# A change to a kernel

A Trainium2 kernel in raw Bass. Each change is traced through the code before it is run; then its result is given, and at the end why.

## The inputs

From the reference program:

~~~python
kernel_name = 'mk_sandwich_d1_jaxref_r8_8b87e7'
~~~

The reference program's inputs, by name, type and shape:

~~~text
L0_attn_hidden_states: float32 [2, 512, 512]
L0_attn_Wq_a: float32 [512, 192]
L0_attn_q_a_ln_w: float32 [192]
L0_attn_Wq_b: float32 [192, 6144]
L0_attn_Wkv_a: float32 [512, 128]
L0_attn_kv_a_ln_w: float32 [64]
L0_attn_Wkv_b: float32 [64, 8192]
L0_attn_Wo: float32 [4096, 512]
L0_ffn_w1q: float32 [1376, 128]
L0_ffn_a1: float32 [2, 512]
L0_ffn_b1: float32 [1376, 2]
L0_ffn_w3q: float32 [1376, 128]
L0_ffn_a3: float32 [2, 512]
L0_ffn_b3: float32 [1376, 2]
L0_ffn_w2q: float32 [512, 344]
L0_ffn_a2: float32 [2, 1376]
L0_ffn_b2: float32 [512, 2]
~~~

## The kernel

This version passes the check below. Parts that the changes do not touch are left out, as marked.

~~~python
import concourse.bass as bass
from concourse import mybir
import numpy as np
F32 = mybir.dt.float32
F32R = mybir.dt.float32r
ALU = mybir.AluOpType
ACT = mybir.ActivationFunctionType
AX = mybir.AxisListType
P = 128
BATCH, SEQ, D = 2, 512, 512
TOK = BATCH * SEQ
TB = TOK // P
QB = SEQ // P
DC = D // P
H, PAIRS = 32, 16
RQ, RKV = 192, 64
NOPE, ROPE, VD = 128, 64, 128
HR = ROPE // 2
LAT = RQ + RKV + ROPE
SCALE = float(NOPE + ROPE) ** -0.5
LN_EPS, RMS_EPS = 1e-5, 1e-6
BIG = 3.0e38
XB = 5
GATE, UP = (5, 6, 0), (7, 2, 1)
YB = (4, 5, 6)
TQ = (XB, 4)
UNITS = 2 * QB
RING = (0, 1, 2, 0, 1, 2, 0, 1, 2, 0, 1, 2, 0, 1, 2, 1)
BACK = [next(d for d in range(1, 17) if RING[k - d] == RING[k]) for k in range(16)]
PU = BATCH * UNITS
WARM = 18
EARLY = {4: ((0, 7, 0),), 5: ((1, 7, 1),), 6: ((2, 7, 2),), 7: ((3, 7, 3), (4, 6, 0)), 10: ((5, 2, 0),)}
NE = 6
WHIGH = PAIRS - 2
HID, RANK = 1376, 2
FOLD = 4
W2C = HID // FOLD
RT = (W2C + P - 1) // P
RROWS = [min(P, W2C - P * r) for r in range(RT)]
SQA_COLS = 2 * 2 * P + 2 * RKV
SQ_COLS = SQA_COLS + 2 * 2 * ROPE
WT0 = 3
SV_COLS = 2 * RKV + 2 * D
LORA_SCALE = 0.5
HALVES = (slice(0, D // 2), slice(D // 2, D))
CST_BYTES = 4 * (3 * SEQ + 8)
class Semaphores(dict):
    __getattr__ = dict.__getitem__
class Map:
    def __init__(self, nc, start, end):
        self.nc, self.at, self.end = nc, start, end
    def take(self, name, shape, dt=F32):
        t = self.nc.alloc_sbuf_tensor_at(name, shape, dt, offset=self.at)
        self.at += (4 * int(np.prod(shape[1:])) + 31) // 32 * 32
        assert self.at <= self.end, (name, self.at, self.end)
        return t
def build(nc, x_d, wa_d, lnw_d, cst_d, kcs_d, sq_d, sv_d, w13_d, bs_d, a13_d, a2_d, w2_d, b2_d, out_d):
    rinv_d = nc.dram_tensor("rinv_scratch", [2, 2, QB, P], F32, kind="Internal").ap()
    wvo_d = nc.dram_tensor("wvo_scratch", [PAIRS, P, D], F32, kind="Internal").ap()
# ... lines 60 to 79 left out
    w2 = att.take("w2", [P, 2, P], F32R)
    kt_hi = att.take("kt_hi", [P, TOK], F32R)
    kt_lo = att.take("kt_lo", [P, TOK], F32R)
    kvn = att.take("kvn", [P, TB, P])
    sv_at = att.at
    sv = att.take("sv", [P, SV_COLS])
    qt_hi = att.take("qt_hi", [P, BATCH, 2, SEQ], F32R)
    qt_lo = att.take("qt_lo", [P, BATCH, 2, SEQ], F32R)
    small = att.take("small", [P, 64])
    qrot = att.take("qrot", [P, 2, SEQ])
    qswp = att.take("qswp", [P, 2, SEQ])
    ss = att.take("ss", [P, 3, SEQ])
    pr = att.take("pr", [P, 4, SEQ])
    rsb = att.take("rsb", [P, 2, SEQ])
    att.at += 32
    pt = att.take("pt", [P, 2, 2, QB, SEQ])
    r16 = qswp[0:4 * QB, 0, 0:P]
    sve = Map(nc, att.at - 4 * 4 * QB * SEQ, att.at).take("sve", [P, NE, SV_COLS])
    pair = Map(nc, att.at + 4 * BATCH * P, att.at + 4 * (BATCH * P + 2 * D + QB * SEQ))
    vs = pair.take("vs", [P, D])
    early = [pr[:, j, :] for j in range(4)] + [ss[:, 2, :], vs[:, :]]
    negmax = small[:, 0:8]
    rsum = small[:, 8:40]
    rinv = small[:, 40:56]
    fir = Map(nc, start + 4 * P + 32 + CST_BYTES, late)
    xa = fir.take("xa", [P, TB, D])
    xn = fir.take("xn", [P, TB, D])
    xt_hi = fir.take("xt_hi", [P, 4, DC, P], F32R)
    xt_lo = fir.take("xt_lo", [P, 4, DC, P], F32R)
    qn = fir.take("qn", [P, TB, 2 * P])
    fi2 = Map(nc, att.at, top)
    kt1 = fi2.take("kt1", [P, BATCH, P])
    wa = fi2.take("wa", [P, DC, LAT])
    wa_hi = fi2.take("wa_hi", [P, DC, LAT], F32R)
    wa_lo = fi2.take("wa_lo", [P, DC, LAT], F32R)
    lnw = fi2.take("lnw", [P, RQ + RKV])
    kcs = fi2.take("kcs", [P, QB, 2, ROPE])
    kra = fir.take("kra", [P, TB, ROPE])
    krb = fir.take("krb", [P, TB, ROPE])
    sqj = fir.take("sqj", [P, 2, RQ])
    st1 = fi2.take("st1", [P, TB, 16])
    wt = fi2.take("wt", [P, 2 * P])
    sqa1 = fi2.take("sqa1", [P, SQA_COLS])
    sqa = (sqa0, sqa1)
# ... lines 124 to 162 left out
    wd = ff3.take("wd", [P, RT, D])
    wd_hi = ff3.take("wd_hi", [P, RT, D], F32R)
    wd_lo = ff3.take("wd_lo", [P, RT, D], F32R)
    z2 = ff3.take("z2", [P, 2, D])
    yo = ff3.take("yo", [P, 2, D])
    st3 = ff3.take("st3", [P, 2, 16])
    st4 = ff3.take("st4", [P, 2, 6])
    bank = [nc.alloc_psum_tensor(f"bank{i}", [P, 512], F32) for i in range(8)]
    def weight(q, part):
        if q in (6, 7):
            return wv2[:, q - 6, part, :]
        return wv[:, (13, 12, 11, 10, 9, 8, None, None, 3, 2, 1, 0, 7, 6, 5, 4)[q], part, :]
    def absorbed(w):
        return bank[6 if isinstance(w, int) and w == 0 else XB]
    def sums(p):
        return rsum[:, 4 * QB * (p % 2):4 * QB * (p % 2 + 1)]
    def sum_of(p, k):
        return sums(p)[:, UNITS + k:UNITS + k + 1] if k < UNITS else sums(p + 1)[:, k - UNITS:k - UNITS + 1]
    def o_bank(b):
        return bank[4] if b else bank[XB]
    def y_bank(t, j=0):
        return bank[UP[0] if j else YB[t % 3]]
    def product(t):
        return t % 2 if t else 6
    def sems(phase, words):
        return Semaphores((n, nc.alloc_semaphore(f"{phase}_{n}")) for n in words.split())
    f = sems("first", """eps_set table_set stats_made_raw ident_zero ident_made wa_in lnw_in cst_in kcs_in stats_made std_made rstd_made xn_made
        x_turned xt_hi_made xt_split wa_hi_made wa_split lat_made squares_summed std_rms_made rstd_rms_made
        q_scaled q_doubled qn_made krot_parts kvn_made kt1_made qk_turned qk_hi_made qk_split""")
    rope = lambda k: sqr[:, :].rearrange("p (k h n) -> p k h n", k=2, h=2)[:, k]
    sve_in = [nc.alloc_semaphore(f"sve_in{j}") for j in range(NE)]
    early_out = [nc.alloc_semaphore(f"early_out{j}") for j in range(NE)]
    x_in = [nc.alloc_semaphore(f"x_in{t}") for t in range(TB)]
    a = sems("attention", """sqa_in0 sqa_in1 sqr_in sv_in wt_made wt_moved wq_made wq_hi_made wq_split rope_hi_made rope_lo_made rope_split q_made q_rotated pe_added qt_hi_made qt_split
        s_made s_masked exp_made p_turned p_moved o_made rinv_made r_made r_moved r_out r_in o_scaled
        wvo_made wvo_moved wvo_out""")
    c = sems("projection", """xn2_made wv_in0 wv_in1 wv_in2 wv_copied wv_hi_made wv_split o_hi_made o_split o_used x1_first x1_in w13_in bs_in a13_in
        dve_step std1_made z_made std2_made half_made fold_made dots_raw dots_made lt_zero y_turned xt2_moved lp_hi_made lp_split""")
    g = sems("forward", """wd_in b2_in a2_in w_hi_made w_split xf_hi_made xf_split bs_hi_made bs_split bs_fixed wd_hi_made wd_split
        gate_made up_made silu_made gu_made la_made fold_added fs_hi_made fs_split l2_hi_made l2_split
        b2_hi_made b2_lo_made b2_split y_made moments_raw moments_made std_made rstd_made shift_made z_made out_made
# ... lines 204 to 207 left out
    with block:
        @block.sync
        def _(sp):
# ... lines 211 to 221 left out
            sp.dma_start(sqa1[:, :], sq_d[1][:, 0:SQA_COLS]).then_inc(a.sqa_in1, 16)
            for j in range(NE):
                sp.dma_start(sve[:, j, :], sv_d[j]).then_inc(sve_in[j], 16)
            sp.dma_start(sv[:, :], sv_d[NE]).then_inc(a.sv_in, 16)
            def send_r(p):
                n = 1 if p == PAIRS else 2
                sp.wait_ge(a.r_moved, p + 1)
                sp.dma_start(rinv_d[0:n].rearrange("s h i q -> (s h i) q"), r16[0:n * UNITS]).then_inc(a.r_out, 16)
                sp.wait_ge(a.r_out, 16 * (p + 1))
                for h in range(2):
                    sp.dma_start(rsb[RKV * h:RKV * (h + 1), 0:n, :],
                                 rinv_d[0:n, h].rearrange("s i q -> s (i q)").unsqueeze(0).to_broadcast([RKV, n, SEQ]))\
                      .then_inc(a.r_in, 16)
            def load_rope(w):
                sp.wait_ge(a.rope_split, w)
                sp.dma_start(sqr[:, :], sq_d[w][:, SQA_COLS:]).then_inc(a.sqr_in, 16)
            def load_factors(w):
                if w - 2 < WT0:
                    sp.wait_ge(a.wq_made, w - 1)
                else:
                    sp.wait_ge(a.wt_made, w - 2 - WT0 + 1)
                sp.dma_start(sqa[w % 2][:, :], sq_d[w][:, 0:SQA_COLS]).then_inc((a.sqa_in0, a.sqa_in1)[w % 2], 16)
            def load_sv(p):
                sp.wait_ge(a.wvo_made, p)
                sp.dma_start(sv[:, :], sv_d[p]).then_inc(a.sv_in, 16)
            def store_wvo(p):
                sp.wait_ge(a.wvo_moved, p + 1)
                sp.dma_start(wvo_d[p], vs[:, :]).then_inc(a.wvo_out, 16)
            for j in range(NE):
                if j == 2:
                    load_rope(1)
                    load_factors(2)
                sp.wait_ge(a.wvo_moved, j + 1)
                sp.dma_start(wvo_d[j], early[j]).then_inc(early_out[j], 16)
            for p in range(PAIRS - 1):
                if p + 2 < PAIRS:
                    load_rope(p + 2)
                if p + 3 < PAIRS:
                    load_factors(p + 3)
                send_r(p)
                if p + NE + 1 < PAIRS:
                    load_sv(p + NE + 1)
                if p + NE < PAIRS:
                    store_wvo(p + NE)
            sp.wait_ge(a.q_made, 4 * PAIRS)
            for k in range(PAIRS // 2):
                if k == 3:
                    send_r(PAIRS - 1)
                if k >= 3:
                    sp.wait_ge(c.wv_split, 2 * (k - 2))
                if k == PAIRS // 2 - 1:
                    sp.wait_ge(a.wvo_out, 16 * (PAIRS - NE))
                    for out in early_out:
                        sp.wait_ge(out, 16)
                sp.dma_start(wv_raw[:, k % 3, :, :], wvo_d[2 * k:2 * k + 2].rearrange("a p n -> p a n"))\
                  .then_inc((c.wv_in0, c.wv_in1, c.wv_in2)[k % 3], 16)
            send_r(PAIRS)
            sp.wait_ge(a.o_made, 2 * PAIRS)
            sp.dma_start(x1[:, 0:2, :], xb[0:2].rearrange("t p d -> p t d")).then_inc(c.x1_first, 16)
            sp.wait_ge(c.wv_split, PAIRS)
# ... lines 282 to 300 left out
        def _(pool):
# ... lines 302 to 309 left out
            def add_rotated(gi, h):
                pool.wait_ge(a.q_rotated, gi + 1)
                nc.gpsimd.tensor_tensor(qrot[RKV:P, h, :], qrot[RKV:P, h, :], qswp[RKV:P, h, :], ALU.add)\
                  .then_inc(a.pe_added, 1)
            def query_lo(gi, b, h, added):
                pool.wait_ge(a.pe_added, added)
                pool.wait_ge(a.qt_hi_made, gi + 1)
                nc.gpsimd.tensor_tensor(qt_lo[:, b, h, P:SEQ], qrot[:, h, P:SEQ], qt_hi[:, b, h, P:SEQ].bitcast(F32), ALU.subtract)\
                  .then_inc(a.qt_split, 1)
            def rope_lo(w):
                pool.wait_ge(a.rope_hi_made, w + 1)
                nc.gpsimd.tensor_tensor(w1_lo[:, :, RKV:P], rope(0), w1_hi[:, :, RKV:P].bitcast(F32), ALU.subtract)\
                  .then_inc(a.rope_lo_made, 1)
                pool.wait_ge(a.rope_lo_made, w + 1)
                nc.gpsimd.tensor_tensor(w2[64:P, :, RKV:P], rope(1)[64:P], w2[64:P, :, RKV:P].bitcast(F32), ALU.subtract)\
                  .then_inc(a.rope_split, 1)
                pool.wait_ge(a.rope_split, w + 1)
            def body(p, last=False):
                for b in (1,) if last else (1, 0):
                    for h in range(2):
                        gi = 4 * p + (2 if b else 4) + h
                        pool.wait_ge(a.qt_split, gi)
                        add_rotated(gi, h)
                        if b and h == 0 and not last:
                            pool.wait_ge(a.pe_added, gi + 1)
                            rope_lo(p + 1)
                        query_lo(gi, b, h, gi + 1)
# ... lines 337 to 376 left out
                        q = (r + 1) % RT
                        pool.wait_ge(g.wd_hi_made, 1)
                        nc.gpsimd.tensor_tensor(wd_lo[:, q, :], wd[:, q, :], wd_hi[:, q, :].bitcast(F32), ALU.subtract)\
                          .then_inc(g.wd_split, 1)
        @block.scalar
        def _(act):
            def lat_view(t):
                return bank[2 + t % 2]
            def weights_hi(w, first=False):
                act.wait_ge(a.wq_made, w + 1)
                act.wait_ge(a.sqr_in, 16 * (w + 1))
                if not first:
                    act.wait_ge(a.q_made, 4 * w)
                pv = absorbed(w)[:, 0:4 * RKV].rearrange("p (k h n) -> p k h n", k=2, h=2)
                nc.scalar.activation(w1_hi[:, :, RKV:P], rope(0), ACT.Copy)
                nc.scalar.activation(w2[:, :, RKV:P], rope(1), ACT.Copy).then_inc(a.rope_hi_made, 1)
                nc.scalar.activation(w1_hi[:, :, 0:RKV], pv[:, 0], ACT.Copy)
                nc.scalar.activation(w2[:, :, 0:RKV], pv[:, 1], ACT.Copy).then_inc(a.wq_hi_made, 1)
            def move_factors(w):
                act.wait_ge(a.wt_made, w - WT0 + 1)
                nc.scalar.activation(wt[:, :], bank[6][:, 0:2 * P], ACT.Copy).then_inc(a.wt_moved, 1)
            def query_hi(gi, b, h, s_done=None):
                act.wait_ge(a.pe_added, gi + 1)
                if s_done is not None:
                    act.wait_ge(a.s_made, s_done)
                nc.scalar.activation(qt_hi[:, b, h, P:SEQ], qrot[:, h, P:SEQ], ACT.Copy).then_inc(a.qt_hi_made, 1)
            def exponent(U, k, s_first=False, old=None):
                n = P * (k % QB + 1)
                act.wait_ge(a.s_masked, U + 1)
                if not s_first:
                    act.wait_ge(a.p_turned, U - 3)
                if old is not None:
                    act.wait_ge(a.rinv_made, old)
                nc.scalar.activation(pr[:, k % 4, 0:n], ss[:, RING[k], 0:n], ACT.Exp, bias=negmax[:, k % 8:k % 8 + 1],
                                     scale=-1.0, accum_out=sum_of(U // PU, k)).then_inc(a.exp_made, 1)
            def move_p(U, k, old=None):
                i, h, b = k % QB, k // QB % 2, k // UNITS
                act.wait_ge(a.p_turned, U + 1)
                if old is not None:
                    act.wait_ge(a.o_made, old)
                nc.scalar.activation(pt[:, b, h, 0:i + 1, i * P:(i + 1) * P],
                                     bank[2 + k % 2][:, 0:(i + 1) * P].rearrange("p (j q) -> p j q", q=P),
                                     ACT.Copy).then_inc(a.p_moved, 1)
            def move_r(p):
                n = UNITS if p == PAIRS else 2 * UNITS
                act.wait_ge(a.r_made, p + 1)
                if p < PAIRS:
                    act.wait_ge(a.p_turned, PU * p + UNITS + 1)
                if p:
                    act.wait_ge(a.o_scaled, 2 * p - 1)
                nc.scalar.activation(r16[0:n], bank[2][0:n, 3 * P:], ACT.Copy).then_inc(a.r_moved, 1)
            def split_weights(q):
                act.wait_ge((c.wv_in0, c.wv_in1, c.wv_in2)[q // 2 % 3], 16 * (q // 6 + 1))
                nc.scalar.activation(weight(q, 0), wv_raw[:, q // 2 % 3, q % 2, :], ACT.Copy)\
                  .then_inc(c.wv_hi_made, 1)
            def split_output(t, hh):
                if t:
                    act.wait_ge(c.o_used, 2 * t + hh - 1)
                if hh:
                    act.wait_ge(a.o_scaled, 2 * PAIRS - (1 if t < QB else 0))
                nc.scalar.activation(o_s[:, hh, 0, :, :], ot[:, t, 8 * hh:8 * hh + 8, :], ACT.Copy)\
                  .then_inc(c.o_hi_made, 1)
            def lora_hi(u):
                act.wait_ge(c.y_turned, u + 1)
                nc.scalar.activation(lx[:, u * P:(u + 1) * P], bank[4][:, 0:P], ACT.Copy,
                                     scale=cst[:, 3 * SEQ:3 * SEQ + 1]).then_inc(c.lp_hi_made, 1)
            def second_deviation(u):
                act.wait_ge(c.dve_step, 9 * u + 7)
                nc.scalar.activation(st2[:, 8:9], st2[:, 7:8], ACT.Sqrt, bias=eps_ln).then_inc(c.std2_made, 1)
            def normalise_sum(u):
                act.wait_ge(c.dve_step, 9 * u + 9)
                if u:
                    act.wait_ge(c.dots_made, u)
                    act.wait_ge(c.fold_made, u)
                nc.scalar.activation(xn2[:, :], x1[:, u, :], ACT.Identity, scale=st2[:, 11:12],
                                     bias=st2[:, 12:13]).then_inc(c.xn2_made, 1)
            def move_turned(u):
                act.wait_ge(c.y_turned, u + 1)
                nc.scalar.activation(xft[:, u * P:(u + 1) * P], bank[4][:, P:2 * P], ACT.Copy).then_inc(c.xt2_moved, 1)
            def body(p, first=False, last=False):
                for k in range(PU):
                    if last and k == 6:
                        split_output(0, 0)
                    if last and k in (13, 14):
                        split_weights(k - 7)
                    if k == UNITS:
                        move_r(p)
                    move_p(PU * p + k, k, 2 * p - 1 + k // UNITS if k % UNITS == 0 and not first else None)
                    n = k + 2
                    if n < PU:
                        exponent(PU * p + n, n, first and n < 4, p if n == UNITS and not first else None)
                    elif not last:
                        exponent(PU * p + n, n - PU, False, p if n == PU and not first else None)
                    if k == (2 if first else 1) and not last:
                        weights_hi(p + 1)
                    if k == 2 and WT0 <= p + 2 < PAIRS:
                        move_factors(p + 2)
                    if k in ((2, 4) if first else (1, 4)):
                        h = k // 4
                        query_hi(4 * p + 2 + h, 1, h, None if first else PU * (p - 1) + UNITS + QB * (h + 1))
                    if k in (9, 12) and not last:
                        h = k // 12
                        query_hi(4 * p + 4 + h, 0, h, PU * p + QB * (h + 1))
                    if k == 10 and p + NE < PAIRS:
                        act.wait_ge(a.wvo_made, p + NE + 1)
                        if first:
                            act.wait_ge(early_out[NE - 1], 16)
                        else:
                            act.wait_ge(a.wvo_out, 16 * p)
                        nc.scalar.activation(vs[:, :], bank[6][:, :], ACT.Copy).then_inc(a.wvo_moved, 1)
            act.wait_ge(f.eps_set, 1)
            nc.scalar.activation(eps[:, 2:3], eps_ln, ACT.Sqrt).then_inc(f.table_set, 1)
            def deviation(t):
                act.wait_ge(f.stats_made, t + 1)
                nc.scalar.activation(st1[:, t, 8:9], st1[:, t, 7:8], ACT.Sqrt, bias=eps_ln).then_inc(f.std_made, 1)
            def move_early(t):
                for j, b, _ in EARLY[t]:
                    act.wait_ge(a.wvo_made, j + 1)
                    nc.scalar.activation(early[j], bank[b][:, :], ACT.Copy).then_inc(a.wvo_moved, 1)
            def turned_hi(u):
                act.wait_ge(f.x_turned, u + 1)
                if u >= 4:
                    act.wait_ge(f.lat_made, u - 3)
                nc.scalar.activation(xt_hi[:, u % 4, :, :], bank[u % 2][:, :].rearrange("p (c n) -> p c n", c=DC),
                                     ACT.Copy).then_inc(f.xt_hi_made, 1)
            deviation(0)
            for t in range(TB + 4):
# ... lines 504 to 517 left out
                if 0 <= t - 4 < TB:
# ... lines 519 to 521 left out
                    if u % QB == 0:
                        nc.scalar.activation(kt1[:, u // QB, :], tq[:, 2 * P:3 * P], ACT.Copy).then_inc(f.kt1_made, 1)
                    nc.scalar.activation(ql_hi[:, :, u * P:(u + 1) * P],
                                         tq[:, 0:2 * P].rearrange("p (c n) -> p c n", c=2), ACT.Copy)
                    nc.scalar.activation(kt_hi[:, u * P:(u + 1) * P], tq[:, 2 * P:3 * P], ACT.Copy)\
                      .then_inc(f.qk_hi_made, 1)
                if t == 0:
                    act.wait_ge(f.wa_in, 16)
                    for k in range(DC):
                        if k == 2:
                            turned_hi(0)
                        nc.scalar.activation(wa_hi[:, k, :], wa[:, k, :], ACT.Copy).then_inc(f.wa_hi_made, 1)
                if t + 1 < TB:
                    deviation(t + 1)
# ... lines 536 to 561 left out
            for t in range(TB + 1):
# ... lines 563 to 583 left out
                if t in (3, 4):
                    nc.scalar.activation(w13_hi[:, t - 3, :], w13[:, t - 3, :], ACT.Copy).then_inc(g.w_hi_made, 1)
                if t == 2:
                    act.wait_ge(c.o_split, 2)
                    act.wait_ge(c.bs_in, 16)
                    nc.scalar.activation(bs_s[:, :], bs[:, :], ACT.Copy, scale=cst[:, 3 * SEQ + 5:3 * SEQ + 6]).then_inc(g.bs_hi_made, 1)
                if t == 3:
                    act.wait_ge(g.b2_in, 16)
                    nc.scalar.activation(b2_s[:, :], b2[:, :], ACT.Copy).then_inc(g.b2_hi_made, 1)
                if t == 5:
                    act.wait_ge(c.o_split, 10)
                    act.wait_ge(c.xt2_moved, QB)
                    nc.scalar.activation(xf_hi[:, 0:SEQ], xft[:, 0:SEQ], ACT.Copy).then_inc(g.xf_hi_made, 1)
            def down_hi(hf, r):
                n = RROWS[r]
                act.wait_ge(g.fold_added, 3 * (3 * hf + r + 1))
                nc.scalar.activation(fs_hi[0:n, hf, r, :], fs[0:n, hf, r, :], ACT.Copy).then_inc(g.fs_hi_made, 1)
            def lora_down_hi(hf):
                act.wait_ge(g.la_made, RT * (hf + 1))
                nc.scalar.activation(l2[:, hf, :], bank[3][:, :], ACT.Copy, scale=LORA_SCALE).then_inc(g.l2_hi_made, 1)
            for hf in range(2):
                for n in range(12):
# ... lines 606 to 618 left out
                    if G == 9:
                        move_turned(TB - 1)
                        lora_hi(TB - 1)
                        act.wait_ge(c.xt2_moved, TB)
                        nc.scalar.activation(xf_hi[:, SEQ:TOK], xft[:, SEQ:TOK], ACT.Copy).then_inc(g.xf_hi_made, 1)
                    if G == 12:
                        act.wait_ge(g.wd_in, 16)
                        nc.scalar.activation(wd_hi[:, :, :], wd[:, :, :], ACT.Copy).then_inc(g.wd_hi_made, 1)
                    if n in (7, 11):
                        down_hi(hf, n // FOLD - 1)
# ... lines 629 to 643 left out
        def _(dve):
            def weights_lo(w):
                dve.wait_ge(a.wq_hi_made, w + 1)
                pv = absorbed(w)[:, 0:4 * RKV].rearrange("p (k h n) -> p k h n", k=2, h=2)
                nc.vector.tensor_tensor(w1_lo[:, :, 0:RKV], pv[:, 0], w1_hi[:, :, 0:RKV].bitcast(F32), ALU.subtract)
                nc.vector.tensor_tensor(w2[64:P, :, 0:RKV], pv[64:P, 1], w2[64:P, :, 0:RKV].bitcast(F32), ALU.subtract)\
                  .then_inc(a.wq_split, 1)
            def rotate_swapped(gi, h, first=False):
                dve.wait_ge(a.q_made, gi + 1)
                if not first:
                    dve.wait_ge(a.pe_added, gi - 1)
                G = bank[6 + h]
                nc.vector.tensor_tensor(qswp[64:96, h, :], G[96:128, :], sin1[96:128, :], ALU.mult)
                nc.vector.tensor_tensor(qswp[96:128, h, :], G[64:96, :], sin1[64:96, :], ALU.mult)
            def rotate_own(gi, h, first=False):
                if not first:
                    dve.wait_ge(a.qt_split, gi - 1)
                    dve.wait_ge(a.s_made, QB * (gi - 2) + 1)
                nc.vector.tensor_tensor(qrot[:, h, :], bank[6 + h][:, :], cos1, ALU.mult).then_inc(a.q_rotated, 1)
            def mask_and_max(U, k, first=False):
                n = P * (k % QB + 1)
                dve.wait_ge(a.s_made, U + 1)
                if BACK[k] == 2 and not first:
                    dve.wait_ge(a.exp_made, U - 1)
                nc.vector.tensor_tensor_reduce(out=ss[:, RING[k], 0:n], in0=bank[k % 2][:, 0:n], in1=mask[:, SEQ - n:SEQ],
                                               scale=-SCALE, scalar=3.4e38, op0=ALU.add, op1=ALU.min,
                                               accum_out=negmax[:, k % 8:k % 8 + 1]).then_inc(a.s_masked, 1)
            def invert(p):
                n = UNITS if p == PAIRS else 2 * UNITS
                dve.wait_ge(a.exp_made, PU * p + n - UNITS if p < PAIRS else PU * PAIRS)
                if p:
                    dve.wait_ge(a.r_made, p)
                nc.vector.reciprocal(rinv[:, 0:n], sums(p)[:, 0:n]).then_inc(a.rinv_made, 1)
            def scale_o(p, b):
                dve.wait_ge(a.r_in, 32 * (p + b + 1))
                dve.wait_ge(a.o_made, 2 * p + b + 1)
                nc.vector.tensor_tensor(ot[:, b * QB:(b + 1) * QB, p, :],
                                        o_bank(b)[:, :].rearrange("p (t n) -> p t n", t=QB),
                                        rsb[:, 1 - b, :].rearrange("p (t n) -> p t n", t=QB), ALU.mult).then_inc(a.o_scaled, 1)
            def split_weights(q):
                raw = wv_raw[:, q // 2 % 3, q % 2, :]
                if q < 6:
                    dve.wait_ge((c.wv_in0, c.wv_in1, c.wv_in2)[q // 2], 16)
                    nc.vector.tensor_copy(weight(q, 0), raw).then_inc(c.wv_copied, 1)
                    dve.wait_ge(c.wv_copied, q + 1)
                else:
                    dve.wait_ge(c.wv_hi_made, q - 5)
                nc.vector.tensor_tensor(weight(q, 1), raw, weight(q, 0).bitcast(F32), ALU.subtract)\
                  .then_inc(c.wv_split, 1)
            def split_output(t, hh):
                dve.wait_ge(c.o_hi_made, 2 * t + hh + 1)
                nc.vector.tensor_tensor(o_s[:, hh, 1, :, :], ot[:, t, 8 * hh:8 * hh + 8, :],
                                        o_s[:, hh, 0, :, :].bitcast(F32), ALU.subtract).then_inc(c.o_split, 1)
            def lora_lo(u):
                dve.wait_ge(c.lp_hi_made, u + 1)
                nc.vector.scalar_tensor_tensor(lx[:, u * P:(u + 1) * P], bank[4][:, 0:P], cst[:, 3 * SEQ + 1:3 * SEQ + 2],
                                               lx[:, u * P:(u + 1) * P].bitcast(F32), ALU.mult, ALU.add)\
                  .then_inc(c.lp_split, 1)
            def body(p, first=False, last=False):
                for k in range(PU):
                    n = k + 2
                    if n < PU or not last:
                        mask_and_max(PU * p + n, n % PU)
                    if k == 7:
                        invert(p)
# ... lines 709 to 712 left out
                    if last and k >= 8:
                        split_weights(k - 8)
                    b, r, gi = (1, k, 4 * p + 2) if k < UNITS else (0, k - UNITS, 4 * p + 4)
                    if k < UNITS or not last:
                        if first and k in (1, 2):
                            rotate_swapped(gi + k - 1, k - 1)
# ... lines 719 to 733 left out
                    if k == (13 if first else 14):
                        scale_o(p, 0)
            nc.vector.memset(sums(0)[:, 0:UNITS], 1.0)
            nc.vector.memset(eps_ln, LN_EPS)
            nc.vector.memset(eps_rms, RMS_EPS).then_inc(f.eps_set, 1)
            def moments(t):
                dve.wait_ge(x_in[t], 16)
                nc.vector.bn_stats(st1[:, t, 0:6], xa[:, t, :]).then_inc(f.stats_made_raw, 1)
                dve.wait_ge(f.stats_made_raw, t + 1)
                nc.vector.bn_aggr(st1[:, t, 6:8], st1[:, t, 0:6]).then_inc(f.stats_made, 1)
            def normalise(t):
                dve.wait_ge(f.std_made, t + 1)
                nc.vector.reciprocal(st1[:, t, 9:10], st1[:, t, 8:9]).then_inc(f.rstd_made, 1)
                dve.wait_ge(f.rstd_made, t + 1)
                nc.vector.tensor_scalar(xn[:, t, :], xa[:, t, :], st1[:, t, 6:7], st1[:, t, 9:10],
                                        ALU.subtract, ALU.mult).then_inc(f.xn_made, 1)
            def turned_lo(u):
                dve.wait_ge(f.xt_hi_made, u + 1)
                nc.vector.tensor_tensor(xt_lo[:, u % 4, :, :], bank[u % 2][:, :].rearrange("p (c n) -> p c n", c=DC),
                                        xt_hi[:, u % 4, :, :].bitcast(F32), ALU.subtract).then_inc(f.xt_split, 1)
# ... lines 754 to 812 left out
            def step(ins, sem):
                steps[0] += 1
                ins.then_inc(sem, 1)
                dve.wait_ge(sem, steps[0])
            def statistics(st, src, sem):
                step(nc.vector.bn_stats(st[:, 0:6], src), sem)
                step(nc.vector.bn_aggr(st[:, 6:8], st[:, 0:6]), sem)
            def second_scale(u):
                dve.wait_ge(c.std2_made, u + 1)
                step(nc.vector.reciprocal(st2[:, 11:12], st2[:, 8:9]), c.dve_step)
                step(nc.vector.tensor_scalar(st2[:, 12:13], st2[:, 6:7], st2[:, 11:12], -1.0, ALU.mult, ALU.mult),
                     c.dve_step)
            def fold_sum(u):
                dve.wait_ge(c.xn2_made, u + 1)
                if u >= 2:
                    dve.wait_ge(c.y_turned, u - 1)
                nc.vector.tensor_reduce(fold[:, u % 2, :], xn2[:, :].rearrange("p (c n) -> p n c", c=DC), AX.X, ALU.add)\
                  .then_inc(c.fold_made, 1)
# ... lines 831 to 847 left out
            def split_gate(n):
                r, k = n // FOLD, n % FOLD
                cols = slice(k * W2C + r * P, k * W2C + r * P + RROWS[r])
                dve.wait_ge(g.w_hi_made, 2)
                nc.vector.tensor_tensor(w13_lo[:, :, cols], w13[:, :, cols], w13_hi[:, :, cols].bitcast(F32),
                                        ALU.subtract).then_inc(g.w_split, 1)
# ... lines 854 to 858 left out
            for t in range(TB + 1):
# ... lines 860 to 893 left out
                if t == 4:
# ... lines 895 to 898 left out
                    dve.wait_ge(g.b2_lo_made, 1)
                    nc.vector.tensor_scalar(b2_s[:, :], b2[:, :], cst[:, 3 * SEQ + 4:3 * SEQ + 5], None, ALU.mult)\
                      .then_inc(g.b2_split, 1)
                if t == 3:
# ... lines 903 to 909 left out
            def down_lo(hf, r):
                n = RROWS[r]
                dve.wait_ge(g.fs_hi_made, 3 * hf + r + 1)
                nc.vector.tensor_tensor(fs_lo[0:n, hf, r, :], fs[0:n, hf, r, :], fs_hi[0:n, hf, r, :].bitcast(F32),
                                        ALU.subtract).then_inc(g.fs_split, 1)
            def lora_down_lo(hf):
                dve.wait_ge(g.l2_hi_made, hf + 1)
                nc.vector.scalar_tensor_tensor(l2[:, hf, :], bank[3][:, :], cst[:, 3 * SEQ + 2:3 * SEQ + 3],
                                               l2[:, hf, :].bitcast(F32), ALU.mult, ALU.subtract).then_inc(g.l2_split, 1)
# ... lines 919 to 954 left out
            def add_sum(u, j=0):
                cols = HALVES[j] if u == TB - 1 else slice(0, D)
                if j == 0:
                    dve.wait_ge(g.z_made, u + 1)
                if u >= 2:
                    dve.wait_ge((g.out_sent0, g.out_sent1)[u % 2], 16 * (u // 2))
                nc.vector.tensor_tensor(yo[:, u % 2, cols], x1[:, u, cols], z2[:, u % 2, cols], ALU.add)\
                  .then_inc(g.out_made, 1)
# ... lines 963 to 986 left out
            add_sum(TB - 1, 1)
            add_sum(TB - 1, 0)
        @block.tensor
        def _(pe):
            def three(out, w_hi, w_lo, x_hi, x_lo, start, stop):
                nc.tensor.matmul(out, w_hi, x_hi, start=start, stop=False)
                nc.tensor.matmul(out, w_hi, x_lo, start=False, stop=False)
                return nc.tensor.matmul(out, w_lo, x_hi, start=False, stop=stop)
            def absorb_query(w):
                factors = sqa[w % 2]
                pe.wait_ge((a.sqa_in0, a.sqa_in1)[w % 2], 16 * (w // 2 + 1))
                for k in range(2):
                    for h in range(2):
                        last = nc.tensor.matmul(absorbed(w)[:, (2 * k + h) * RKV:(2 * k + h + 1) * RKV],
                                                factors[:, (2 * h + k) * P:(2 * h + k + 1) * P],
                                                factors[:, 4 * P + h * RKV:4 * P + (h + 1) * RKV], start=True, stop=True)
                last.then_inc(a.wq_made, 1)
            def multiply_factors(w):
                factors = sqa[w % 2]
                pe.wait_ge((a.sqa_in0, a.sqa_in1)[w % 2], 16 * (w // 2 + 1))
                pe.wait_ge(a.q_rotated, 4 * w - 5)
                for h in range(2):
                    last = nc.tensor.matmul(bank[6][RKV * h:RKV * (h + 1), 0:2 * P],
                                            factors[:, 4 * P + h * RKV:4 * P + (h + 1) * RKV],
                                            factors[:, 2 * h * P:2 * (h + 1) * P], start=True, stop=True)
                last.then_inc(a.wt_made, 1)
            def turn_factors(w):
                pe.wait_ge(a.wt_moved, w - WT0 + 1)
                nc.tensor.transpose(absorbed(w)[:, 0:P], wt[:, 0:P], ident[:, :])
                nc.tensor.transpose(absorbed(w)[:, P:2 * P], wt[:, P:2 * P], ident[:, :]).then_inc(a.wq_made, 1)
            def query(gi, b, h, w=None, first=False):
                if w is not None:
                    pe.wait_ge(a.wq_split, w + 1)
                    pe.wait_ge(a.rope_split, w + 1)
                if not first:
                    pe.wait_ge(a.q_rotated, gi - 1)
                out, tok = bank[6 + h][:, :], slice(b * SEQ, (b + 1) * SEQ)
                three(out, w1_hi[:, h, :], w1_lo[:, h, :], ql_hi[:, 0, tok], ql_lo[:, 0, tok], True, False)
                nc.tensor.matmul(out, w2[:, h, :], ql_hi[:, 1, tok], start=False, stop=False)
                nc.tensor.matmul(out, w2[:, h, :], ql_lo[:, 1, tok], start=False, stop=True).then_inc(a.q_made, 1)
            def scores(U, k, gi, first=False):
                i, h, b = k % QB, k // QB % 2, k // UNITS
                if i == 0:
                    pe.wait_ge(a.pe_added, gi + 1)
                    if U in (0, UNITS):
                        pe.wait_ge(f.kt1_made, b + 1)
                if i == 1:
# ... lines 1034 to 1036 left out
                if i == 0:
                    nc.tensor.matmul(bank[k % 2][:, 0:P], qrot[:, h, 0:P], kt1[:, b, :], start=True, stop=True)\
                      .then_inc(a.s_made, 1)
                    return
                keys = slice(b * SEQ, b * SEQ + (i + 1) * P)
                three(bank[k % 2][:, 0:(i + 1) * P], qt_hi[:, b, h, i * P:(i + 1) * P], qt_lo[:, b, h, i * P:(i + 1) * P],
                      kt_hi[:, keys], kt_lo[:, keys], True, True).then_inc(a.s_made, 1)
            def turn_p(U, k, first=False, r=None):
                pe.wait_ge(a.exp_made, U + 1)
                if not first:
                    pe.wait_ge(a.p_moved, U - 1)
                if r is not None:
                    turn_r(r)
                for j in range(k % QB + 1):
                    last = nc.tensor.transpose(bank[2 + k % 2][:, j * P:(j + 1) * P], pr[:, k % 4, j * P:(j + 1) * P],
                                               ident[:, :])
                last.then_inc(a.p_turned, 1)
            def output(p, b):
                pe.wait_ge(a.p_moved, UNITS * (2 * p + b + 1))
                if p:
                    pe.wait_ge(a.o_scaled, 2 * p + b - 1)
                for j in range(QB):
                    for h in range(2):
                        last = nc.tensor.matmul(o_bank(b)[RKV * h:RKV * (h + 1), j * P:SEQ], kvn[:, QB * b + j, 0:RKV],
                                                pt[:, b, h][:, j, j * P:SEQ], start=(j == 0), stop=(j == QB - 1),
                                                skip_group_check=True)
                last.then_inc(a.o_made, 1)
            def turn_r(p):
                n = UNITS if p == PAIRS else 2 * UNITS
                pe.wait_ge(a.rinv_made, p + 1)
                nc.tensor.transpose(bank[2][0:n, 3 * P:], rinv[:, 0:n], ident[:, :]).then_inc(a.r_made, 1)
            def absorb_output(j, b=XB, w=sv):
                pe.wait_ge(a.sv_in if j >= NE else sve_in[j], 16 * (j - NE + 1) if j >= NE else 16)
                for h in range(2):
                    last = nc.tensor.matmul(bank[b][RKV * h:RKV * (h + 1), :], w[:, h * RKV:(h + 1) * RKV],
                                            w[:, 2 * RKV + h * D:2 * RKV + (h + 1) * D], start=True, stop=True)
                last.then_inc(a.wvo_made, 1)
            def absorb_early(t):
                for j, b, moved in EARLY[t]:
                    if moved:
                        pe.wait_ge(a.wvo_moved, moved)
                    if b == 6:
                        pe.wait_ge(a.wq_split, 1)
                    if b == 2:
                        pe.wait_ge(f.qn_made, TB - 1)
                    absorb_output(j, b, sve[:, j, :])
            def project(t, hh, ks=range(PAIRS // 2)):
                pe.wait_ge(c.o_split, 2 * t + hh + 1)
                if t >= 2 and hh == 0:
                    pe.wait_ge(c.z_made, t - 1)
                for k in ks:
                    q = 8 * hh + k
                    if t == 0:
                        pe.wait_ge(c.wv_split, q + 1)
                    last = three(bank[product(t)][:, :], o_s[:, hh, 0, k, :], o_s[:, hh, 1, k, :],
                                 weight(q, 0), weight(q, 1), q == 0, q == PAIRS - 1)
                if PAIRS // 2 - 1 in ks:
                    last.then_inc(c.o_used, 1)
            def body(p, first=False, last=False):
                for k in range(PU):
                    n = k + 2
                    if n < PU:
                        scores(PU * p + n, n, 4 * p + n // QB)
                    elif not last:
                        scores(PU * p + n, n - PU, 4 * p + 4)
                    if k == 0 and not last:
                        if first:
                            pe.wait_ge(f.qk_split, TB - 1)
                        else:
                            pe.wait_ge(a.o_scaled, 2 * p - 1)
                        if p + 1 < WT0:
                            absorb_query(p + 1)
                        else:
                            turn_factors(p + 1)
                    if k == 2 and not first:
                        if p + 2 < PAIRS:
                            multiply_factors(p + 2)
                        output(p - 1, 1)
                    if k == 5 and WT0 <= p + 2 < PAIRS:
                        pe.wait_ge(a.wt_moved, p + 2 - WT0 + 1)
                    if k in (5, 7) and not last:
                        query(4 * p + 4 + k // 7, 0, k // 7, p + 1)
                    if k == 10:
                        if p + NE < PAIRS:
                            pe.wait_ge(a.q_rotated, 4 * p + 5)
                            absorb_output(p + NE, 6)
                        if not last:
                            pe.wait_ge(a.wq_split, p + 2)
                        output(p, 0)
                    if last and k in (11, 12, 13, 14, 15):
                        project(0, 0, {11: (0,), 12: (1,), 13: (2,), 14: (3, 4), 15: (5,)}[k])
                    if k == 13 and p + NE < PAIRS:
                        pe.wait_ge(a.wvo_moved, p + NE + 1)
                    if k in (13, 15) and not last:
                        query(4 * p + 6 + k // 15, 1, k // 15)
                    if first and k == 0:
                        pe.wait_ge(a.wvo_moved, NE)
                    turn_p(PU * p + k, k, first and k < 2, p if k == UNITS else None)
                    if first and k < 2:
                        if k == 0:
                            pe.wait_ge(f.qk_split, TB)
                        query(2 + k, 1, k)
            def latents(u):
                pe.wait_ge(f.xt_split, u + 1)
                if u >= 2:
                    pe.wait_ge(f.qn_made, u - 1)
                for k in range(DC):
                    if u == 0:
                        pe.wait_ge(f.wa_split, k + 1)
                    last = three(bank[2 + u % 2][:, 0:LAT], xt_hi[:, u % 4, k, :], xt_lo[:, u % 4, k, :],
                                 wa_hi[:, k, :], wa_lo[:, k, :], k == 0, k == DC - 1)
                last.then_inc(f.lat_made, 1)
            pe.wait_ge(f.ident_made, 1)
            for _ in range(WARM):
                nc.tensor.transpose(bank[7][:, 0:P], ident[:, :], ident[:, :])
            for t in range(TB + 4):
                if 0 <= t - 1 < TB:
# ... lines 1154 to 1157 left out
                    for k in range(DC):
                        last = nc.tensor.transpose(bank[u % 2][:, k * P:(k + 1) * P], xn[:, u, k * P:(k + 1) * P],
                                                   ident[:, :])
                    last.then_inc(f.x_turned, 1)
                if 0 <= t - 4 < TB:
# ... lines 1163 to 1167 left out
                    if u >= 2:
                        pe.wait_ge(f.qk_split, u - 1)
                    nc.tensor.transpose(tq[:, 0:P], qn[:, u, 0:P], ident[:, :])
                    nc.tensor.transpose(tq[:, P:2 * P], qn[:, u, P:2 * P], ident[:, :])
                    nc.tensor.transpose(tq[:, 2 * P:3 * P], kvn[:, u, :], ident[:, :]).then_inc(f.qk_turned, 1)
                if t == TB:
                    pe.wait_ge(f.qk_split, QB)
                    pe.wait_ge(a.wvo_moved, NE - 1)
                    for h in range(2):
                        query(h, 0, h, 0 if h == 0 else None, first=True)
                if t == 1 or 1 <= t - 2 < TB:
                    latents(max(t - 2, 0))
# ... lines 1180 to 1190 left out
            body(PAIRS - 1, last=True)
            output(PAIRS - 1, 1)
            def turn_y(u):
                pe.wait_ge(c.fold_made, u + 1)
                pe.wait_ge(c.dots_made, u + 1)
                if u:
                    pe.wait_ge(c.xt2_moved, u)
                    pe.wait_ge(c.lp_split, u)
                nc.tensor.transpose(bank[4][:, P:2 * P], fold[:, u % 2, :], ident[:, :])
                nc.tensor.transpose(bank[4][:, 0:P], lt[:, u % 2, :, :].rearrange("p g n -> p (g n)"), ident[:, :]).then_inc(c.y_turned, 1)
            turn_r(PAIRS)
            pe.wait_ge(a.s_masked, PU * PAIRS)
            project(0, 0, (6, 7))
            project(0, 1)
# ... lines 1205 to 1210 left out
            def hidden(which, G):
                n, tok = G % 12, slice(G // 12 * SEQ, (G // 12 + 1) * SEQ)
                j = n % FOLD * W2C + n // FOLD * P
                return bank[(GATE, UP)[which][G % 3]][0:RROWS[n // FOLD], :], slice(j, j + RROWS[n // FOLD]), tok
            def gate_or_up(which, G):
                out, cols, tok = hidden(which, G)
                three(out, w13_hi[:, which, cols], w13_lo[:, which, cols], xf_hi[:, tok], xf_lo[:, tok], True, False)
            def low_rank(G):
                for j in range(4):
                    out, cols, tok = hidden(j % 2, G + j // 2)
                    nc.tensor.matmul(out, bs_s[32 * j:32 * j + 32, cols], lx[32 * j:32 * j + 32, tok], start=False, stop=True,
                                     tile_position=(32 * j, 0)).then_inc((g.gate_made, g.up_made)[j % 2], 1)
            def lora_down(hf, r):
# ... lines 1224 to 1228 left out
                for k in range(FOLD):
                    last = nc.tensor.matmul(bank[3][32 * k:32 * k + 32, :], a2[0:rows, r, k, :], gu[0:rows, (G + k) % 8, :],
                                            start=(r == 0), stop=(r == RT - 1), tile_position=(0, 32 * k),
                                            skip_group_check=True)
# ... lines 1233 to 1236 left out
            for hf in range(2):
                for n in range(12):
                    G = 12 * hf + n
# ... lines 1240 to 1264 left out
            for t in range(TB):
# ... lines 1266 to 1274 left out
                for j, cols in enumerate(HALVES if t == TB - 1 else (slice(0, D),)):
                    for r in range(RT):
                        n = RROWS[r]
                        three(y_bank(t, j)[:, cols], fs_hi[0:n, hf, r, q:q + P], fs_lo[0:n, hf, r, q:q + P],
                              wd_hi[0:n, r, cols], wd_lo[0:n, r, cols], r == 0, False)
                    nc.tensor.matmul(y_bank(t, j)[:, cols], l2[:, hf, q:q + P], b2_s[:, cols], start=False, stop=True)\
                      .then_inc(g.y_made, 1)
def kernel(**inputs):
    import concourse.bacc as bacc
    from concourse.bass_utils import run_bass_kernel_spmd
    I = {k.removeprefix("L0_"): np.asarray(v) for k, v in inputs.items()}
# ... lines 1286 to 1288 left out
    def put(shape, *parts):
        a = np.zeros(shape, f32)
        for at, v in parts:
            a[at] = v
        return a
    wkv_a = np.concatenate([I["attn_Wkv_a"][:, :RKV], I["attn_Wkv_a"][:, RKV:][:, evens_odds]], 1)
    wa = np.concatenate([I["attn_Wq_a"], wkv_a], 1).reshape(DC, P, LAT).transpose(1, 0, 2)
# ... lines 1296 to 1299 left out
    cst = np.zeros((P, 3 * SEQ + 8), f32)
    cst[:, SEQ - P:SEQ] = np.where(np.arange(P)[None, :] > np.arange(P)[:, None], f32(-BIG), f32(0))
    cst[:64, SEQ:2 * SEQ] = 1
    cst[64:, SEQ:2 * SEQ] = np.concatenate([cos.T, cos.T])
# ... lines 1304 to 1330 left out
    a2r = I["ffn_a2"].reshape(RANK, FOLD, W2C)
    a2 = put((P, RT, FOLD, 32), *[((slice(0, RROWS[r]), r, slice(None), slice(g * RANK, (g + 1) * RANK)),
                                   a2r[:, :, r * P:r * P + RROWS[r]].transpose(2, 1, 0)) for r in range(RT)
                                  for g in range(3)])
# ... lines 1335 to 1340 left out
    args = [nc.dram_tensor(k, v.shape, F32, kind="ExternalInput").ap() for k, v in arrays.items()]
    out = nc.dram_tensor("out", x.shape, F32, kind="ExternalOutput").ap()
    build(nc, *args, out)
    r = run_bass_kernel_spmd(nc, [arrays], core_ids=[0])
    return r.results[0]["out"]
~~~

## The check

Each version is built for the chip and then run in the instruction-level simulator with its race detector on. The run must end, and the outputs must be finite and agree with the reference within bounds. A version can fail by a data race, a semaphore race, a deadlock, NaN or inf, wrong values, a read of memory that it has not written, or a refusal by the build. The simulator fills memory that was never written with NaN and refuses most reads of bytes that still belong to an earlier tile.

## Change 1, to the kernel above

~~~diff
--- before.py
+++ after.py
@@ -97,6 +97,7 @@
     sve = Map(nc, att.at - 4 * 4 * QB * SEQ, att.at).take("sve", [P, NE, SV_COLS])
     pair = Map(nc, att.at + 4 * BATCH * P, att.at + 4 * (BATCH * P + 2 * D + QB * SEQ))
     vs = pair.take("vs", [P, D])
+    pt_even = pair.take("pt_even", [P, QB, SEQ])
     early = [pr[:, j, :] for j in range(4)] + [ss[:, 2, :], vs[:, :]]
     negmax = small[:, 0:8]
     rsum = small[:, 8:40]
@@ -180,6 +181,8 @@
         return sums(p)[:, UNITS + k:UNITS + k + 1] if k < UNITS else sums(p + 1)[:, k - UNITS:k - UNITS + 1]
     def o_bank(b):
         return bank[4] if b else bank[XB]
+    def turned(p, b, h):
+        return pt_even if b and h == 0 and p % 2 == 0 else pt[:, b, h]
     def y_bank(t, j=0):
         return bank[UP[0] if j else YB[t % 3]]
     def product(t):
@@ -256,9 +259,9 @@
             for p in range(PAIRS - 1):
                 if p + 2 < PAIRS:
                     load_rope(p + 2)
+                send_r(p)
                 if p + 3 < PAIRS:
                     load_factors(p + 3)
-                send_r(p)
                 if p + NE + 1 < PAIRS:
                     load_sv(p + NE + 1)
                 if p + NE < PAIRS:
@@ -394,7 +397,7 @@
                 nc.scalar.activation(w2[:, :, 0:RKV], pv[:, 1], ACT.Copy).then_inc(a.wq_hi_made, 1)
             def move_factors(w):
                 act.wait_ge(a.wt_made, w - WT0 + 1)
-                nc.scalar.activation(wt[:, :], bank[6][:, 0:2 * P], ACT.Copy).then_inc(a.wt_moved, 1)
+                nc.scalar.activation(wt[:, :], bank[7][:, 0:2 * P], ACT.Copy).then_inc(a.wt_moved, 1)
             def query_hi(gi, b, h, s_done=None):
                 act.wait_ge(a.pe_added, gi + 1)
                 if s_done is not None:
@@ -414,7 +417,7 @@
                 act.wait_ge(a.p_turned, U + 1)
                 if old is not None:
                     act.wait_ge(a.o_made, old)
-                nc.scalar.activation(pt[:, b, h, 0:i + 1, i * P:(i + 1) * P],
+                nc.scalar.activation(turned(U // PU, b, h)[:, 0:i + 1, i * P:(i + 1) * P],
                                      bank[2 + k % 2][:, 0:(i + 1) * P].rearrange("p (j q) -> p j q", q=P),
                                      ACT.Copy).then_inc(a.p_moved, 1)
             def move_r(p):
@@ -461,7 +464,7 @@
                         split_weights(k - 7)
                     if k == UNITS:
                         move_r(p)
-                    move_p(PU * p + k, k, 2 * p - 1 + k // UNITS if k % UNITS == 0 and not first else None)
+                    move_p(PU * p + k, k, {0: 2 * p - 1, UNITS + QB: 2 * p}.get(k) if not first else None)
                     n = k + 2
                     if n < PU:
                         exponent(PU * p + n, n, first and n < 4, p if n == UNITS and not first else None)
@@ -469,7 +472,7 @@
                         exponent(PU * p + n, n - PU, False, p if n == PU and not first else None)
                     if k == (2 if first else 1) and not last:
                         weights_hi(p + 1)
-                    if k == 2 and WT0 <= p + 2 < PAIRS:
+                    if k == 11 and WT0 <= p + 2 < PAIRS:
                         move_factors(p + 2)
                     if k in ((2, 4) if first else (1, 4)):
                         h = k // 4
@@ -477,7 +480,7 @@
                     if k in (9, 12) and not last:
                         h = k // 12
                         query_hi(4 * p + 4 + h, 0, h, PU * p + QB * (h + 1))
-                    if k == 10 and p + NE < PAIRS:
+                    if k == 11 and p + NE < PAIRS:
                         act.wait_ge(a.wvo_made, p + NE + 1)
                         if first:
                             act.wait_ge(early_out[NE - 1], 16)
@@ -1004,9 +1007,9 @@
             def multiply_factors(w):
                 factors = sqa[w % 2]
                 pe.wait_ge((a.sqa_in0, a.sqa_in1)[w % 2], 16 * (w // 2 + 1))
-                pe.wait_ge(a.q_rotated, 4 * w - 5)
+                pe.wait_ge(a.q_rotated, 4 * (w - 2) + 6)
                 for h in range(2):
-                    last = nc.tensor.matmul(bank[6][RKV * h:RKV * (h + 1), 0:2 * P],
+                    last = nc.tensor.matmul(bank[7][RKV * h:RKV * (h + 1), 0:2 * P],
                                             factors[:, 4 * P + h * RKV:4 * P + (h + 1) * RKV],
                                             factors[:, 2 * h * P:2 * (h + 1) * P], start=True, stop=True)
                 last.then_inc(a.wt_made, 1)
@@ -1058,7 +1061,7 @@
                 for j in range(QB):
                     for h in range(2):
                         last = nc.tensor.matmul(o_bank(b)[RKV * h:RKV * (h + 1), j * P:SEQ], kvn[:, QB * b + j, 0:RKV],
-                                                pt[:, b, h][:, j, j * P:SEQ], start=(j == 0), stop=(j == QB - 1),
+                                                turned(p, b, h)[:, j, j * P:SEQ], start=(j == 0), stop=(j == QB - 1),
                                                 skip_group_check=True)
                 last.then_inc(a.o_made, 1)
             def turn_r(p):
@@ -1108,18 +1111,18 @@
                             absorb_query(p + 1)
                         else:
                             turn_factors(p + 1)
-                    if k == 2 and not first:
-                        if p + 2 < PAIRS:
-                            multiply_factors(p + 2)
+                    if last and k == 2:
                         output(p - 1, 1)
-                    if k == 5 and WT0 <= p + 2 < PAIRS:
-                        pe.wait_ge(a.wt_moved, p + 2 - WT0 + 1)
                     if k in (5, 7) and not last:
                         query(4 * p + 4 + k // 7, 0, k // 7, p + 1)
-                    if k == 10:
+                    if k == 11:
                         if p + NE < PAIRS:
                             pe.wait_ge(a.q_rotated, 4 * p + 5)
                             absorb_output(p + NE, 6)
+                        if WT0 <= p + 2 < PAIRS:
+                            multiply_factors(p + 2)
+                        if not first and not last:
+                            output(p - 1, 1)
                         if not last:
                             pe.wait_ge(a.wq_split, p + 2)
                         output(p, 0)
@@ -1127,6 +1130,8 @@
                         project(0, 0, {11: (0,), 12: (1,), 13: (2,), 14: (3, 4), 15: (5,)}[k])
                     if k == 13 and p + NE < PAIRS:
                         pe.wait_ge(a.wvo_moved, p + NE + 1)
+                    if k == 15 and WT0 <= p + 2 < PAIRS:
+                        pe.wait_ge(a.wt_moved, p + 2 - WT0 + 1)
                     if k in (13, 15) and not last:
                         query(4 * p + 6 + k // 15, 1, k // 15)
                     if first and k == 0:
~~~

### Trace

1. Hunks in order.
 - `pt_even` [P, QB, SEQ] is taken from `pair` after `vs`.
 - `turned(p, b, h)` selects `pt_even` for b=1, h=0, even p; otherwise `pt[:, b, h]`.
 - SP: `send_r(p)` is issued before `load_factors(p + 3)`.
 - `move_factors` reads bank 7 instead of 6.
 - `move_p` writes through `turned`; its `o_made` wait moves from k=0, 8 to k=0, 12.
 - ACT: `move_factors` moves from k=2 to 11, the `vs` copy from 10 to 11.
 - `multiply_factors` writes bank 7 and waits for `q_rotated` 4(w-2)+6.
 - `output` reads through `turned`.
 - PE body: `output(p-1,1)` and `multiply_factors` move from k=2 to 11 (k=2 stays for the last body); `absorb_output` and `output(p,0)` move from 10 to 11; the `wt_moved` wait moves from k=5 to 15.

2. Space. `pair` starts 256 floats past `att.at` and holds 2·512+2048 = 3072 floats. `vs` takes 512 and `pt_even` 2048, 2560 in all, so the assert in `take` holds for these two. In floats from `att.at`, `pt_even` is 768..2816. The printed `fi2` takes give `kt1` 0..256, `wa` 256..1536, `wa_hi` 1536..2816, `wa_lo` from 2816. So `pt_even` covers the end of `wa` and all of `wa_hi`, and stops where `wa_lo` begins; `wt`, `st1` and `sqa1` lie further on.

3. Are `wa` and `wa_hi` dead at the first write? That write is ACT's `move_p` at p=0, k=8, behind `act.wait_ge(a.p_turned, U + 1)`. PE issues `turn_p` after every `latents`, and the Trainium skill's TensorE page says matmuls start and complete in program order, so the `wa_hi` reads are over. `wa` was read by ACT itself and by the split behind `f.wa_split`, for which `latents(0)` waited. Closed.

4. Buffer reuse with `output(p-1,1)` late. `o_made` counts: body 0 gives 1 (output(0,0)); body 1 at k=11 gives 2 (output(0,1)) and 3; body p gives 2p and 2p+1; body 15 gives 30 at k=2, 31 at k=11, then 32. At p=1, k=8..11 writes `pt[:,1,0]` while output(0,1) still has to read `pt_even`: different bytes. At p=2, `pt_even` is rewritten at k=8; its reader output(0,1) was `o_made` 2, and k=0 waited for 2p-1 = 3. At p=14, the reader output(12,1) is 26, and k=0 waited for 27. h=1 remains single-buffered: k=12 waits for 2p, which is output(p-1,1). b=0 is rewritten from k=0 behind 2p-1 = output(p-1,0). No slot is overwritten early.

5. Is every `pt_even` element read also written? `move_p` for i=0..3 writes blocks 0..i at query columns i·P..(i+1)·P; `output` reads block j at j·P..SEQ. These match. Writer and reader agree on parity, since U // PU is p for the k passed and `output(p-1,1)` passes p-1. Both forms are float32 and indexed as three dimensions.

6. Bank 7. Before k=11, PE wrote query 4p+4 to bank 6 (k=5) and 4p+5 to bank 7 (k=7). The new wait is 4p+6: `rotate_own(4p+5)` has finished reading bank 7, and its swapped reads precede it in DVE order. At p=1, w=3, the value is 10. ACT copies bank 7 after `wt_made` p. The next bank-7 writer is query 4p+7 at k=15, preceded by `pe.wait_ge(a.wt_moved, p + 2 - WT0 + 1)`, value p. The p=13 trip (w=15) has the same guards; p=14 and 15 skip it. No bank conflict.

7. `wt` and factors. The write in body p, k=11 must follow `turn_factors(p+1)` at k=0: ACT's `weights_hi(p+1)` at k=1 waited for `wq_made` p+2. `turn_factors(p+1)` wants `wt_moved` p-1, supplied in body p-1. `load_factors(p+3)` wants `wt_made` p-1, which is `multiply_factors(p+1)` in body p-1. The `sqa_in` counts are unchanged: w=3 needs 32 on `sqa_in1`, its second load. The SP swap makes no new cycle: it puts `load_factors(p+3)` behind `send_r(p)`, which waits for `move_r(p)` at k=8 of body p, and the load's first user is `multiply_factors(p+3)` at k=11 of body p+1.

8. Bank 6 and `vs`. `absorb_output(p+NE, 6)` still waits for `q_rotated` 4p+5. ACT copies at k=11, and PE waits for `wvo_moved` at k=13 before query 4p+6. The ACT copy follows `exponent` 13, which needs score 13, issued at PE k=11; nothing there needs PE k=13.

9. Banks 4 and 5. `output(p-1,1)` waits for `o_scaled` 2p-2, so bank 4's former result is consumed. `output(p,0)` waits for 2p-1 and `wq_split` p+2, as bank 5 needs.

10. Can PE k=11 block a party it depends on? It needs `p_moved` through k=7, scores 13 and `q_rotated` 4p+6. `rotate_own(4p+5)` waits for `s_made` 16p+13, that is score 12, issued at PE k=10; and for `qt_split` 4p+4, which rests on ACT's k=4 `query_hi`. ACT's k=11 `move_p` needs `turn_p(11)`, after the outputs, and the outputs need only older moves. ACT's k=12 stop on `o_made` 2p is released by PE k=11 without needing ACT's k=12.

11. The open point is DVE's place for `rotate_own(4p+5)` and `scale_o(p-1,1)`, in the omitted part of `body`. If the rotation came at iteration 12, its `mask_and_max` 14 would need PE k=12, and a cycle would result. The same holds for a `scale_o(p-1,1)` placed before the rotation. The printed facts lean the other way: ACT uses that rotation at k=12, and `scale_o(p-1,1)` needs `r_in` 32(p+1). That comes from `send_r(p)` after `move_r` at k=8 and two DMA trips, each about 2 µs fixed by the Trainium skill's DMA page. `scale_o(p,0)` stands at 14, or 13 in the first body. The positions are not printed and are not assumed.

12. End of life. The last `pt_even` read is output(14,1), kept at k=2 of body 15. SP's `wv_raw` loads may start once `q_made` is 64, before that read; where `wv_raw` and `wv2` lie is in omitted lines, as is any further take from `pair`. The printed condition `q_made` fits the query operands dying rather than this region. ACT's k=13 weight splits follow `o_made` 30.

13. Forecast. The riskiest new access is the write of `pt_even` in body p while output(p-2,1) could still read it; the `o_made` wait of 2p-1 at k=0 closes it. Bank 7's sharing is closed by `q_rotated` 4p+6 and the k=15 `wt_moved` wait. No printed line leads to a failure. What remains is a possible cycle through unprinted DVE positions, then an unprinted overlap. A pass is the likelier result.

Verdict before the run: it passes the check (chance of passing: 70 in 100).

### Result

The version passed the check. It also gave the right result on a Trainium2 chip.

## Why change 1 passed

A near version deadlocked:

~~~text
DeadlockException: Deadlock detected!
simulate(): machine quiescent with 11 timeline(s) still parked — deadlock:
  Core 0: PE waits for ACT, ACT waits for PE.
  Core 0: PE is stuck at I-5784 (EventSemaphore, just before kernel.py:1054): attention_exp_made (Sem170) is 26 and must be >= 27. ACT I-1334 (Activation, kernel.py:413) would add 1, but comes 2 instructions after I-1331, where ACT is stuck; 229 more instructions would add to it.
  Core 0: ACT is stuck at I-1331 (Activation, kernel.py:420): attention_o_made (Sem173) is 1 and must be >= 2. PE I-5809 (Matmult, kernel.py:1063) would add 1, but comes 21 instructions after I-5784, where PE is stuck; 30 more instructions would add to it.
[cut]
~~~

From that version to this one:

~~~diff
--- before.py
+++ after.py
@@ -465,5 +465,5 @@
                     if k == UNITS:
                         move_r(p)
-                    move_p(PU * p + k, k, 2 * p - 1 + k // UNITS if k % UNITS == 0 and not first else None)
+                    move_p(PU * p + k, k, {0: 2 * p - 1, UNITS + QB: 2 * p}.get(k) if not first else None)
                     n = k + 2
                     if n < PU:
~~~

The easiest break is the moved `output(p - 1, 1)`: with PE now issuing it at k == 11, ACT may not wait for it before it has supplied what PE needs to reach k == 11.

The near version shows this. At p = 1, k = 8 its `2 * p - 1 + k // UNITS` gives 2, so ACT stops in `move_p` at `attention_o_made` 1. The exponents issued by then give `exp_made` 26. PE is at `turn_p` for U = 26 (k = 10) and needs 27. ACT would supply that only after its k = 8 `move_p`; PE reaches the output only after `turn_p`. The message names both sides.

In this version, `{0: 2 * p - 1, UNITS + QB: 2 * p}` puts the wait at k = 12. PE's k = 11 outputs need `p_moved` only through k = 7.

The later wait is safe because `turned` alternates the h = 0 buffer. At p = 1, k = 8 to 11 write `pt[:, 1, 0]`, while `output(0, 1)` reads `pt_even` and `pt[:, 1, 1]`. The h = 1 half is rewritten from k = 12, behind 2p, which is `output(p - 1, 1)`. When `pt_even` returns at even p, its reader `output(p - 2, 1)` is count 2p - 2, below the 2p - 1 waited for at k = 0. The rule comes from the code and the message.

The trace in hindsight. The forecast was right. Steps 4 and 10 decided it: the first closed the buffer reuse, the second showed that "ACT's k=12 stop on `o_made` 2p is released by PE k=11".

Step 7 is false in part: "`load_factors(p+3)` wants `wt_made` p-1" holds from p = 2. At p = 0 and 1, `w - 2 < WT0`, so it waits for `wq_made` 2 and 3, which come from `absorb_query` for w = 1 and 2. The conclusion stands.

Step 11 left the DVE positions open, and step 12 the placement of `wv_raw` and `wv2`; both rested on left-out lines. The simulator run shows no deadlock and no race from them, and the separate chip run gave the right result. Step 3 also placed `turn_p` after every `latents` by way of left-out lines.

To carry over. When a consumer is issued later on one in-order queue, check every wait for it on the other engine: the wait must come after all work the first queue needs to get there, and a buffer must cover the writes that now run ahead of it.
